# A change to a kernel

A Trainium2 kernel in raw Bass. Each change is traced through the code before it is run; then its result is given, and at the end why.

## The inputs

From the reference program:

~~~python
kernel_name = 'mk_flamingo_gated_d1_seqx_r8_43b7f8'
~~~

The reference program's inputs, by name, type and shape:

~~~text
x: float32 [32, 100, 128]
ctx_512: float32 [32, 1444, 64]
g_xattn: float32 [1]
g_ffn: float32 [1]
L0_xattn_Wq: float32 [128, 128]
L0_xattn_Wkv: float32 [256, 64]
L0_xattn_Wo: float32 [128, 128]
L0_ffn_wqkv: float32 [24, 128]
L0_ffn_w1: float32 [8, 704, 128]
L0_ffn_w2: float32 [8, 128, 352]
~~~

## The kernel

This version passes the check below. Parts that the changes do not touch are left out, as marked.

~~~python
from contextlib import ExitStack
import numpy as np
import concourse.bass as bass
from concourse import mybir
F32 = mybir.dt.float32
I32 = mybir.dt.int32
U32 = mybir.dt.uint32
BF16 = mybir.dt.bfloat16
ALU = mybir.AluOpType
ACT = mybir.ActivationFunctionType
AX = mybir.AxisListType
B, NQ, D = 32, 100, 128
NK, L = 1444, 64
H, HD = 16, 8
NP = H // 2
E, F = 8, 352
EPS = 1e-5
SCALE = HD ** -0.5
LOWEST = -3.0e38
KT = -(-NK // 128)
ROWS = H * NQ
RT = -(-ROWS // 128)
CH = [482, 482, 480]
CO = [0, 482, 964]
NC = len(CH)
SM = RT * NC
UNITS = 2 * KT
HW = ROWS // 2
PW = 2 * NQ
KPART = [0, 0, 0, 1, 1, 2]
QPART = [0, 1, 2, 0, 1, 0]
UROWS = len(KPART) * HD
KROWS = 2 * UROWS + 2
CB = 4
CT = CB * NQ
NCH = B // CB
FT = [(0, 128), (128, 128), (256, 96)]
TOK = B * NQ
LN_STEPS, RT_STEPS = 9, 26
REGION = TOK + 256
TILES = -(-2 * TOK // 128) + E - 1
SPARE = E
PEEL = 4
SLOTS = 4
assert (TILES - 1 - PEEL) % SLOTS == 0
ROW = D + 2
DMA = 16
COPIES = 2 * len(KPART)
AHEAD = 13
PLAN = [[] for _ in range(UNITS)]
# ... lines 51 to 60 left out
FIRST = [("k", 0, n) for n in range(NC)] + [("s", 0, n) for n in range(SM)] + [("k", 1, n) for n in range(NC)] \
    + [("m", 0, 0)] + [("s", 1, n) for n in range(4)] + [("v", 0, n) for n in range(NC)] \
    + [("s", 1, n) for n in range(4, AHEAD)]
ALL = "skvmoytnrc"
STEPS = [[] for _ in range(UNITS)]
# ... lines 66 to 71 left out
TAIL = [("o", B - 1), ("c", B - 2), ("y", B - 1), ("n", B - 1), ("r", B - 1), ("c", B - 1)]
def kinds_of(i):
    return "skvmt" if i == 0 else "skvmoytnr" if i == 1 else "svmoynrc" if i == B - 2 else \
        "oynrc" if i == B - 1 else ALL
def uses_of(kinds):
    return [use for units in PLAN for use in units if use[0] in kinds]
# ... lines 78 to 83 left out
PACKED = _at
FULL = TOK // 128 + 1
def key_rows(t):
    return min(128, NK - 128 * t)
def score_rows(t):
    return min(128, ROWS - 128 * t)
def build(nc, x, ctx_t, g_x, g_f, wq_t, wk_t, wv_t, wo_t, wr_t, w1_t, w2_t,
          ident, head_mask, pick_num, pick_den, rank, pack, out):
    with ExitStack() as stack:
        def sb(name, shape, dt=F32):
            return stack.enter_context(nc.sbuf_tensor(name, shape, dt))
        def sem(name):
            return stack.enter_context(nc.semaphore(name))
        xs = sb("xs", [NQ, B * D])
        q_part = sb("q_part", [128, 3, B * NQ], BF16)
        ctx = sb("ctx", [L, 2, NK])
        k_full = sb("k_full", [128, NK])
        k_rest = sb("k_rest", [128, NK])
# ... lines 102 to 110 left out
        q_block = sb("q_block", [128, 2, H, NQ], BF16)
        maxes = sb("maxes", [128, 2, RT, NC])
        neg_max = sb("neg_max", [128, RT])
        max_row = sb("max_row", [RT, 2, 128], BF16)
# ... lines 115 to 117 left out
        xn = sb("xn", [NQ, 2, CT * D // NQ])
        wq = sb("wq", [D, D])
        wk = sb("wk", [L, D])
        wv = sb("wv", [L, D])
        wo = sb("wo", [D, D])
        wr = sb("wr", [D, 3 * E])
        idn = sb("idn", [128, 128])
        hmask = sb("hmask", [128, H], BF16)
        pnum = sb("pnum", [128, 4, 128])
        pden = sb("pden", [128, 4, 128])
        rnk = sb("rnk", [NQ, E])
        g_in = sb("g_in", [NQ, 2])
        g_tanh = sb("g_tanh", [NQ, 2])
        stats = sb("stats", [NQ, B * 6])
        mean = sb("mean", [NQ, B])
# ... lines 133 to 150 left out
        rows_d = nc.dram_tensor("sorted_rows", [E * REGION + SPARE * 128, ROW], F32).ap()
        y_d = nc.dram_tensor("expert_out", [2 * TOK + (E + SPARE) * 128, D], F32).ap()
# ... lines 153 to 156 left out
        assert E * 2 * F <= half
        w2 = k_flat[:, half:half + E * len(FT) * D].rearrange("p (e t d) -> p e t d", e=E, t=len(FT))
        v_flat = v_ones[:].rearrange("p a b c d -> p (a b c d)")
        w_end = half + E * len(FT) * D
        zeros = k_flat[:, w_end:w_end + (E + SPARE) * ROW].rearrange("p (t r) -> p t r", r=ROW)
        y_in = [k_flat[0:NQ, n * B * D:(n + 1) * B * D] for n in (0, 1)]
        def const(name, rows=128):
            return packed[0:rows, PACK[name][0]:PACK[name][1]]
        past_end = k_rest[0:1, 776:776 + TILES * E].rearrange("q (s e) -> q s e", e=E)
        q_flat = q_full[:].rearrange("p a n -> p (a n)")
        is_full = q_flat[0:1, 0:E * FULL].rearrange("q (e j) -> q e j", e=E)
        partial = q_flat[0:1, 224:224 + E * E].rearrange("q (e j) -> q e j", e=E)
        e_tiles, e_end, e_jump = (q_flat[0:1, 288 + n * E:288 + (n + 1) * E] for n in range(3))
        jumped, row_of, expert_of = (q_flat[0:1, 320 + n * TILES:320 + (n + 1) * TILES] for n in range(3))
        past_jump = q_rest[:].rearrange("p a n -> p (a n)")[0:1, 0:TILES * E].rearrange("q (s e) -> q s e", e=E)
        room = [0]
        def take(cols, n):
            room[0] += cols * n
            return v_flat[:, room[0] - cols * n:room[0]].rearrange("p (n c) -> p n c", n=n)
        t_row, t_x, t_silu = take(ROW, SLOTS), take(128, 2), take(F, 2)
        t_hid, t_turn, t_y = take(F, 2), take(3 * 128, 2), take(D, SLOTS)
        ps = stack.enter_context(nc.psum_tensor("ps", [128, 8, 512], F32))
        RING, OB = 4, 7
        x_in = sem("x_in")
        const_in = sem("const_in")
        w_in = sem("w_in")
        ctx_in = [sem("ctx_in0"), sem("ctx_in1")]
        k_in = sem("k_in")
        q_in = sem("q_in")
        max_in = sem("max_in")
        cleared = sem("cleared")
        v_step = sem("v_step")
        a_step = sem("a_step")
        v_asks = sem("v_asks")
        tanh_done = sem("tanh_done")
        stats_ready = sem("stats_ready")
        xn_ready = sem("xn_ready")
        xn_turned = sem("xn_turned")
        xt_ready = sem("xt_ready")
        q_made = sem("q_made")
        q_scaled = sem("q_scaled")
        q_split = sem("q_split")
        k_made = sem("k_made")
        k_taken = sem("k_taken")
        k_parted = sem("k_parted")
# ... lines 202 to 252 left out
        t_y_out = [sem(f"t_y_out{n}") for n in range(SLOTS)]
        y_back = [sem(f"y_back{n}") for n in range(NCH)]
        added = sem("added")
        out_done = sem("out_done")
        block = stack.enter_context(nc.Block())
        def at(i, it, off):
            return i + off
        def ring_read(eng, kind, b, n):
            if kind in "st":
                eng.wait_ge(sm_taken, b * SM + n + 1)
            elif kind == "k":
                eng.wait_ge(k_taken, b * NC + n + 1)
            elif kind == "v":
                eng.wait_ge(v_taken, b * NC + n + 1)
            elif kind == "m":
                eng.wait_ge(row_ready, b * 2 + 2)
            elif kind == "o":
                eng.wait_ge(on_ready, b + 1)
            elif kind == "y":
                eng.wait_ge(y_added, b + 1)
            elif kind == "n":
                eng.wait_ge(x2_ready, b + 1)
            elif kind == "r":
                eng.wait_ge(mixed_ready, b + 1)
            else:
                eng.wait_ge(spots_ready, b + 1)
        def batches(eng, body, last=B):
            for i in range(4):
                body(i, i // 2, i % 2, kinds_of(i), kinds_of(i - 1) if i else None)
            with eng.Fori(2, B // 2 - 1) as it:
                for par in (0, 1):
                    body(it * 2 + par, it, par, ALL, ALL)
            for i in (B - 2, B - 1):
                body(i, i // 2, i % 2, kinds_of(i), kinds_of(i - 1))
        def tiles(eng, body, lag=0):
            values = {}
            for s in range(PEEL):
                body(s, s // SLOTS, s % SLOTS, s, values)
            with eng.Fori(0, (TILES - 1 - PEEL) // SLOTS) as it:
                values = {}
                for s in range(PEEL, PEEL + SLOTS):
                    body(it * SLOTS + s, it + s // SLOTS, s % SLOTS, s, values)
            values = {}
            for s in range(TILES - 1, TILES + lag):
                body(s, s // SLOTS, s % SLOTS, s, values)
        @block.sync
        def _(sp):
            step = CB * 2
            for dst, src in ((idn, ident), (wq, wq_t), (wk, wk_t)):
                sp.dma_start(dst[:], src).then_inc(const_in, DMA)
            sp.dma_start(ctx[:, 0, :], ctx_t[0]).then_inc(ctx_in[0], DMA)
            for n in range(0, B, step):
                sp.dma_start(xs[:, n * D:(n + step) * D].rearrange("q (b d) -> q b d", b=step),
                             x[n:n + step].rearrange("b q d -> q b d")).then_inc(x_in, DMA)
            sp.dma_start(ctx[:, 1, :], ctx_t[1]).then_inc(ctx_in[1], DMA)
            for dst, src in ((hmask, head_mask), (wv, wv_t), (wo, wo_t), (wr, wr_t), (rnk, rank),
                             (pnum, pick_num), (pden, pick_den), (packed, pack)):
                sp.dma_start(dst[:], src).then_inc(const_in, DMA)
            for n, g in enumerate((g_x, g_f)):
                sp.dma_start(g_in[:, n:n + 1], g.rearrange("(a b) -> a b", a=1).to_broadcast([NQ, 1])) \
                    .then_inc(const_in, DMA)
            def held(value):
                return value if isinstance(value, int) else sp.snap(sp.to_reg(value))
            def stacks(b, par, parts, tokens):
                sp.wait_ge(k_taken, parts)
                sp.wait_ge(k_parted, parts)
                for s, part in enumerate(KPART):
                    src = (k_hi[:, par, :], k_mid[:], k_lo[:])[part]
                    for u in (0, 1):
                        r = u * UROWS + s * HD
                        sp.dma_start(k_stack[r:r + HD, par, :, :], src[64 * u:64 * u + 64, :]).then_inc(k_in, DMA)
                if isinstance(b, int) and b == 0:
                    sp.wait_ge(q_split, 1)
                for s, part in enumerate(QPART):
                    for u in (0, 1):
                        r = u * UROWS + s * HD
                        dst = q_stack[r:r + HD, par, 0:ROWS].rearrange("p (h n) -> p h n", h=NP)
                        sp.dma_start(dst[:, :, u * NQ:(u + 1) * NQ],
                                     q_part[64 * u:64 * u + 64, part, bass.ds(tokens, NQ)]).then_inc(q_in, DMA)
            def max_rows(par, parts):
                sp.wait_ge(row_ready, parts)
                for n in (0, 1):
                    dst = q_stack[2 * UROWS + n:2 * UROWS + n + 1, par, :].rearrange("p (t n) -> p t n", t=RT)
                    sp.dma_start(dst, max_row[:, n, :]).then_inc(max_in, DMA)
            sp.wait_ge(cleared, 6)
            stacks(0, 0, NC, 0)
            sp.wait_ge(v_made, NC)
            max_rows(0, 2)
            sp.wait_ge(q_split, NCH)
            def body(i, it, par, kinds, before):
                if "s" not in kinds:
                    return
                units, copies, copied = held(i * UNITS), held((i + 1) * (COPIES * DMA)), held((i + 1) * (2 * DMA))
                parts, tokens, turned = held((i + 2) * NC), held((i + 1) * NQ), held((i + 2) * 2)
                if "k" in kinds:
                    src = ctx_t[bass.ds(i + 2, 1)].rearrange("a l k -> (a l) k")
                    sp.dma_start(ctx[:, par, :], src).then_inc(ctx_in[par], DMA)
                if "o" in kinds:
                    sp.wait_ge(st_made, units)
                sp.wait_ge(k_in, copies)
                sp.wait_ge(q_in, copies)
                stacks(i + 1, 1 - par, parts, tokens)
                sp.wait_ge(max_in, copied)
                sp.wait_ge(v_made, parts)
                max_rows(1 - par, turned)
# ... lines 358 to 360 left out
            sp.wait_ge(st_made, B * UNITS)
            for t, (f0, fr) in enumerate(FT):
                sp.dma_start(w2[0:fr, :, t, :], w2_t[:, f0:f0 + fr, :].rearrange("e f d -> f e d")).then_inc(w_in, DMA)
            sp.wait_ge(zeros_ready, 2)
# ... lines 365 to 371 left out
            def load_tile(s, turn, slot, step, values):
                row = sp.value_load(table[0:1, 0, bass.ds(s, 1)], min_val=0,
                                    max_val=E * REGION + (SPARE - 1) * 128)
                if not isinstance(s, int) or s >= SLOTS:
                    past = s - (SLOTS - 1)
                    past = past if isinstance(past, int) else held(past)
                    sp.wait_ge(t_x_turned, past)
                    sp.wait_ge(t_dest_ready, past)
                sp.dma_start(t_row[:, slot, :], rows_d[bass.ds(row, 128), :]).then_inc(t_row_in[slot], DMA)
            tiles(sp, load_tile)
            for slot in range(SLOTS):
                sp.wait_ge(t_y_out[slot], len(range(slot, TILES, SLOTS)) * DMA)
            for c in range(NCH):
                for n in (0, 1):
                    sp.dma_start(y_in[n][:, c * CB * D:(c + 1) * CB * D].rearrange("q (b d) -> q b d", b=CB),
                                 y_d[n * TOK + c * CT:n * TOK + (c + 1) * CT].rearrange("(b q) d -> q b d", b=CB)) \
                        .then_inc(y_back[c], DMA)
            for c in range(NCH):
                sp.wait_ge(added, 2 * c + 2)
                sp.dma_start(out[c * CB:(c + 1) * CB].rearrange("b q d -> q b d"),
                             xs[:, c * CB * D:(c + 1) * CB * D].rearrange("q (b d) -> q b d", b=CB)) \
                    .then_inc(out_done, DMA)
            sp.wait_ge(out_done, NCH * DMA)
        @block.gpsimd
        def _(pool):
            pool.memset(q_stack[:], 0.0).then_inc(cleared, 1)
            pool.memset(maxes[:], 0.0).then_inc(cleared, 1)
            pool.memset(v_ones[:, :, :, :, 2 * HD:32], 1.0).then_inc(cleared, 1)
            pool.wait_ge(cleared, 3)
            pool.memset(v_ones[:, :, KT - 1, :, :], 0.0).then_inc(cleared, 1)
            pool.wait_ge(cleared, 4)
            pool.memset(v_ones[0:key_rows(KT - 1), :, KT - 1, :, 2 * HD:32], 1.0).then_inc(cleared, 1)
            pool.memset(k_stack[2 * UROWS:KROWS, :, :, :], 1.0).then_inc(cleared, 1)
            def root(b):
                pool.wait_ge(var_ready, b + 1)
                pool.tensor_tensor(ln[:, 4:5], ln[:, 3:4], const("root", NQ), ALU.pow).then_inc(root_ready, 1)
            def scatter(dst, where, src, done):
                pool.indirect_dma_start(dst, bass.IndirectOffsetOnAxis(ap=where, axis=0), src, None) \
                    .then_inc(done, DMA)
            placed = pool.alloc_register("placed")
            pool.reg_mov(placed, 2 * 3)
            def put_rows(b, par):
                if isinstance(b, int):
                    pool.wait_ge(places_ready, 2 * (b + 1))
                else:
                    pool.wait_ge(places_ready, placed)
                    pool.reg_add(placed, placed, 2)
                for n in (0, 1):
                    scatter(rows_d, place[:, par, n:n + 1], choice[:, par, n, :], rows_out[par])
            def block_q(b, par):
                q = q_part[:, 0, bass.ds(b * NQ, NQ)]
                pool.tensor_tensor(q_block[:, par, :, :], q.unsqueeze(1).to_broadcast([128, H, NQ]),
                                   hmask[:].unsqueeze(2).to_broadcast([128, H, NQ]), ALU.mult).then_inc(block_ready, 1)
            def part_k(b, par):
                pool.wait_ge(k_taken, (b + 1) * NC)
                if not (isinstance(b, int) and b == 0):
                    pool.wait_ge(k_in, b * COPIES * DMA)
                pool.tensor_tensor(k_mid[:], k_full[:], k_hi[:, par, :], ALU.subtract).then_inc(k_parted, 1)
                pool.tensor_tensor(k_rest[:], k_full[:], k_hi[:, par, :], ALU.subtract).then_inc(k_parted, 1)
                pool.wait_ge(k_parted, b * 3 + 2)
                pool.tensor_tensor(k_lo[:], k_rest[:], k_mid[:], ALU.subtract).then_inc(k_parted, 1)
            pool.wait_ge(const_in, DMA * 13)
            part_k(0, 0)
            pool.wait_ge(q_scaled, 1)
            block_q(0, 0)
            block_q(1, 1)
            part_k(1, 1)
            pool.wait_ge(q_scaled, NCH)
            def body(i, it, par, kinds, before):
                if "k" in kinds:
                    pool.wait_ge(sm_made, (i + 1) * SM)
                    block_q(i + 2, par)
                if "n" in kinds:
                    root(i - 1)
                if "k" in kinds:
                    part_k(i + 2, par)
                if "c" in kinds:
                    put_rows(i - 2, par)
            batches(pool, body)
            pool.wait_ge(st_made, B * UNITS)
            pool.memset(zeros, 0.0).then_inc(zeros_ready, 1)
            pool.wait_ge(zeros_ready, 1)
            pool.tensor_copy(zeros[:, :, D + 1], const("spare")).then_inc(zeros_ready, 1)
            put_rows(B - 2, 0)
            pool.wait_ge(zeros_ready, 2)
            pool.wait_ge(fill_ready, 1)
            for n in range(2 * E):
                if n == E:
                    root(B - 1)
                scatter(rows_d, fill_place[:, n:n + 1], zeros[:, n % E, :], fill_out)
            pool.wait_ge(fill_out, 2 * E * DMA)
            put_rows(B - 1, 1)
            put = pool.alloc_register("put")
            pool.reg_mov(put, PEEL + 1)
            def put_tile(s, turn, slot, step, values):
                if isinstance(s, int):
                    pool.wait_ge(t_y_ready, s + 1)
                else:
                    pool.wait_ge(t_y_ready, put)
                    pool.reg_add(put, put, 1)
                scatter(y_d, t_dest[:, slot:slot + 1], t_y[:, slot, :], t_y_out[slot])
            tiles(pool, put_tile)
        @block.scalar
        def _(act):
            act.wait_ge(const_in, DMA * 13)
            act.wait_ge(cleared, 6)
            act.activation(g_tanh[:], g_in[:], ACT.Tanh).then_inc(tanh_done, 1)
            def root():
                act.wait_ge(v_asks, 1)
                act.activation(tmp[:, 3, :], tmp[:, 2, :], ACT.Sqrt).then_inc(a_step, 1)
            def take_xt(c):
                act.wait_ge(xn_turned, c + 1)
                act.activation(xt[:, c * CT:(c + 1) * CT], ps[:, c % 2, 0:CT], ACT.Copy).then_inc(xt_ready, 1)
            def take_first(uses):
                for n_use, (kind, b, n) in enumerate(uses):
                    if kind == "k":
                        take_k(b, 0, b % 2, n, RING + n_use % 3)
                    elif kind == "v":
                        take_v(b, b % 2, n, RING + n_use % 3)
            def take_q(c):
                if c >= 2:
                    act.wait_ge(q_split, c - 1)
                act.wait_ge(q_made, c + 1)
                src = ps[:, 2 + c % 2, 0:CT]
                act.activation(q_full[:, c % 2, :], src, ACT.Copy, scale=SCALE)
                act.activation(q_part[:, 0, c * CT:(c + 1) * CT], src, ACT.Copy, scale=SCALE).then_inc(q_scaled, 1)
            def take_k(b, it, par, n, bank):
                act.wait_ge(k_made, b * NC + n + 1)
                if n == 0 and not isinstance(b, int) or n == 0 and b >= 1:
                    act.wait_ge(k_parted, b * 3)
                if n == 0 and (not isinstance(b, int) or b >= 2):
                    act.wait_ge(sm_made, (b - 1) * SM)
                    act.wait_ge(k_in, (b - 1) * COPIES * DMA)
                src = ps[:, bank, 0:CH[n]]
                act.activation(k_full[:, CO[n]:CO[n] + CH[n]], src, ACT.Copy)
                act.activation(k_hi[:, par, CO[n]:CO[n] + CH[n]], src, ACT.Copy).then_inc(k_taken, 1)
            def take_v(b, par, n, bank):
                act.wait_ge(v_made, b * NC + n + 1)
                if n == 0 and (not isinstance(b, int) or b >= 2):
                    act.wait_ge(pv_done, (b - 1) * UNITS)
                full = sum(key_rows(t) == 128 for t in range(4 * n, 4 * n + 4))
                src = ps[:, bank, :].rearrange("p (t h c) -> p t h c", t=4, h=NP)
                dst = v_ones[:, par, 4 * n:4 * n + 4, :, 0:2 * HD]
                last = act.activation(dst[:, 0:full], src[:, 0:full], ACT.Copy)
                if full < 4:
                    r = key_rows(KT - 1)
                    last = act.activation(dst[0:r, full], src[0:r, full], ACT.Copy)
                last.then_inc(v_taken, 1)
            take_first(FIRST[:NC])
            root()
            for c in range(NCH):
                take_xt(c)
                if c >= 1:
                    take_q(c - 1)
            take_q(NCH - 1)
            take_first([("", 0, 0)] * NC + FIRST[NC:])
            used = [len(FIRST)]
            def copy_o(b, last=False):
                act.wait_ge(pv_done, (b + 1) * UNITS)
                if not isinstance(b, int) or b >= 1:
                    act.wait_ge(nd_made, b)
                act.activation(o_sum[:], ps[:, OB, 0:4 * NQ], ACT.Copy).then_inc(o_copied, 1)
            def take_turned(b, bank):
                act.wait_ge(x2_turned, b + 1)
                if not isinstance(b, int) or b >= 1:
                    act.wait_ge(mixed_made, b)
                act.activation(x_turned[:], ps[:, bank, 0:NQ], ACT.Copy).then_inc(x2_ready, 1)
            def take_mixed(b, bank):
                act.wait_ge(mixed_made, b + 1)
                if not isinstance(b, int) or b >= 1:
                    act.wait_ge(counted, b)
                act.activation(mixed[:], ps[0:NQ, bank, 0:3 * E], ACT.Copy).then_inc(mixed_ready, 1)
            def take_spots(b, bank):
                act.wait_ge(spots_made, b + 1)
                act.activation(spots[:], ps[:, bank, 0:2 * E], ACT.Copy).then_inc(spots_ready, 1)
            def exp_products(b):
                act.wait_ge(less_ready, b + 1)
                act.activation(outer[:, 1, :], outer[:, 0, :], ACT.Exp).then_inc(exp_ready, 1)
            def exp_ratio(b):
                act.wait_ge(diff_ready, b + 1)
                act.activation(pick[:, 3:4], pick[:, 2:3], ACT.Exp).then_inc(ratio_ready, 1)
            def body(i, it, par, kinds, before):
                for u in range(UNITS):
                    act.wait_ge(st_made, i * UNITS + u + 1)
                    if not isinstance(i, int) or i * UNITS + u >= 4:
                        act.wait_ge(pv_done, i * UNITS + u - 3)
                    r = key_rows(u // 2)
                    act.activation(probs[0:r, u % 4, :].rearrange("p (a n) -> p a n", a=2),
                                   ps[0:r, 2 * (u % 2):2 * (u % 2) + 2, 0:CT], ACT.Exp).then_inc(exp_done, 1)
                    if u == 1 and "o" in kinds:
                        copy_o(i - 1)
                    for kind, off, n in PLAN[u]:
                        if kind in kinds:
                            bank = RING + used[0] % 3
                            used[0] += 1
                            if kind == "k":
                                take_k(i + off, it, par, n, bank)
                            elif kind == "v":
                                take_v(i + off, 1 - par, n, bank)
                            elif kind == "n":
                                take_turned(i - 1, bank)
                            elif kind == "r":
                                take_mixed(i - 1, bank)
                            elif kind == "c":
                                take_spots(i - 2, bank)
                    if u == 3 and "c" in kinds:
                        exp_products(i - 2)
                    if u == 13 and "c" in kinds:
                        exp_ratio(i - 2)
# ... lines 581 to 583 left out
            exp_ratio(B - 2)
            for n_use, (kind, b) in enumerate(TAIL):
                bank = RING + (used[0] + n_use) % 3
                if kind == "n":
                    take_turned(b, bank)
# ... lines 589 to 594 left out
            def take_x(s):
                act.wait_ge(t_x_turned, s + 1)
                if not isinstance(s, int) or s >= 2:
                    act.wait_ge(t_h_made, s - 1)
                par = carried["slot"] % 2
                act.activation(t_x[:, par, :], ps[:, 6, 0:128], ACT.Copy).then_inc(t_x_ready, 1)
# ... lines 601 to 624 left out
        def _(dve):
            steps = [0]
            def step(ins):
                ins.then_inc(v_step, 1)
                steps[0] += 1
                dve.wait_ge(v_step, steps[0])
            def norm():
                dve.wait_ge(stats_ready, B)
                st = stats[:].rearrange("q (b s) -> q s b", s=6)
                step(dve.tensor_tensor(tmp[:, 0, :], st[:, 1, :], st[:, 4, :], ALU.add))
                step(dve.tensor_scalar(mean[:], tmp[:, 0, :], 0.5, None, ALU.mult))
                step(dve.tensor_tensor(tmp[:, 1, :], st[:, 1, :], st[:, 4, :], ALU.subtract))
                step(dve.tensor_tensor(tmp[:, 0, :], tmp[:, 1, :], tmp[:, 1, :], ALU.mult))
                step(dve.scalar_tensor_tensor(tmp[:, 1, :], tmp[:, 0, :], D / 4, st[:, 2, :], ALU.mult, ALU.add))
                step(dve.tensor_tensor(tmp[:, 0, :], tmp[:, 1, :], st[:, 5, :], ALU.add))
                dve.tensor_scalar(tmp[:, 2, :], tmp[:, 0, :], 1.0 / D, EPS, ALU.mult, ALU.add).then_inc(v_asks, 1)
                dve.wait_ge(a_step, 1)
                step(dve.reciprocal(tmp[:, 0, :], tmp[:, 3, :]))
                step(dve.tensor_tensor(tmp[:, 1, :], tmp[:, 0, :], tmp[:, 0, :], ALU.mult))
                step(dve.tensor_tensor(tmp[:, 3, :], tmp[:, 1, :], tmp[:, 2, :], ALU.mult))
                step(dve.tensor_scalar(tmp[:, 1, :], tmp[:, 3, :], -0.5, 1.5, ALU.mult, ALU.add))
                step(dve.tensor_tensor(rstd[:], tmp[:, 0, :], tmp[:, 1, :], ALU.mult))
            def norm_chunk(c):
                if c >= 2:
                    dve.wait_ge(xn_turned, c - 1)
                for t in range(CB):
                    b = c * CB + t
                    ins = dve.tensor_scalar(xn[:, c % 2, t * D:(t + 1) * D], xs[:, b * D:(b + 1) * D],
                                            mean[:, b:b + 1], rstd[:, b:b + 1], ALU.subtract, ALU.mult)
                ins.then_inc(xn_ready, 1)
            def split_q(c):
                of = slice(c * CT, (c + 1) * CT)
                dve.wait_ge(q_scaled, c + 1)
                full, rest = q_full[:, c % 2, :], q_rest[:, c % 2, :]
                step(dve.tensor_tensor(rest, full, q_part[:, 0, of], ALU.subtract))
                step(dve.tensor_copy(q_part[:, 1, of], rest))
                dve.tensor_tensor(q_part[:, 2, of], rest, q_part[:, 1, of], ALU.subtract).then_inc(q_split, 1)
            def statistics(b):
                dve.bn_stats(stats[:, bass.ds(b * 6, 6)], xs[:, bass.ds(b * D, D)]).then_inc(stats_ready, 1)
            dve.wait_ge(x_in, (B // CB // 2) * DMA)
            with dve.Fori(0, NCH) as c:
                for t in range(CB):
                    statistics(c * CB + t)
            norm()
            for c in range(NCH):
                norm_chunk(c)
                if c >= 2:
                    split_q(c - 2)
            split_q(NCH - 2)
            split_q(NCH - 1)
            def take_max(b, par, n, bank):
                t, c = n // NC, n % NC
                r = score_rows(t)
                dve.wait_ge(sm_made, b * SM + n + 1)
                if n == 0 and (not isinstance(b, int) or b >= 2):
                    dve.wait_ge(neg_ready, b - 1)
                dve.tensor_reduce(maxes[0:r, par, t, c:c + 1], ps[0:r, bank, 0:CH[c]], AX.X, ALU.max) \
                    .then_inc(sm_taken, 1)
            def join_max(b, par):
                dve.wait_ge(sm_taken, b * SM + SM)
                if not isinstance(b, int) or b >= 1:
                    dve.wait_ge(row_ready, b * 2)
                dve.tensor_reduce(neg_max[:], maxes[:, par, :, :], AX.X, ALU.max, negate=True).then_inc(neg_ready, 1)
            def part_max(b, bank):
                dve.wait_ge(max_turned, b + 1)
                if not isinstance(b, int) or b >= 1:
                    dve.wait_ge(max_in, b * 2 * DMA)
                dve.tensor_copy(max_row[:, 0, :], ps[0:RT, bank, 0:128]).then_inc(row_ready, 1)
                dve.wait_ge(row_ready, b * 2 + 1)
                dve.tensor_tensor(max_row[:, 1, :], ps[0:RT, bank, 0:128], max_row[:, 0, :], ALU.subtract) \
                    .then_inc(row_ready, 1)
            def divide(b, bank):
                dve.wait_ge(nd_made, b + 1)
                dve.reciprocal(den_inv[:], ps[:, bank, 0:NQ]).then_inc(inv_ready, 1)
                dve.wait_ge(inv_ready, b + 1)
                if not isinstance(b, int) or b >= 1:
                    dve.wait_ge(y_made, b)
                dve.tensor_tensor(o_norm[:], ps[:, bank, 128:128 + NQ], den_inv[:], ALU.mult).then_inc(on_ready, 1)
            def add_y(b, bank):
                dve.wait_ge(y_made, b + 1)
                row = xs[:, bass.ds(b * D, D)]
                dve.scalar_tensor_tensor(row, ps[0:NQ, bank, 0:D], g_tanh[:, 0:1], row, ALU.mult, ALU.add) \
                    .then_inc(y_added, 1)
            cube = [outer[:, n, :].rearrange("q (i j) -> q i j", i=E) for n in range(3)]
            wide = [NQ, E, E]
            def second_norm(b, turn, par, n):
                if n in (3, 4, 5, 6, 8, 9, 10):
                    dve.wait_ge(ln_step, b * LN_STEPS + {3: 2, 4: 4, 5: 5, 6: 6, 8: 7, 9: 8, 10: 9}[n])
                if n == 1:
                    dve.wait_ge(y_added, b + 1)
                    statistics(b)
                _, mean0, m2_0, _, mean1, m2_1 = (stats[:, bass.ds(b * 6 + m, 1)] for m in range(6))
                if n == 2:
# ... lines 718 to 740 left out
                elif n == 10:
                    if not isinstance(b, int) or b >= 2:
                        dve.wait_ge(rows_out[par], turn * (2 * DMA))
                    for m in (0, 1):
                        dve.tensor_scalar(choice[:, par, m, 0:D], xs[:, bass.ds(b * D, D)], ln[:, 1:2], ln[:, 7:8],
                                          ALU.subtract, ALU.mult)
                    dve.tensor_copy(choice[:, par, :, D + 1], packed[0:NQ, bass.ds(b * 2 + PACK["token"][0], 2)]) \
                        .then_inc(norm_ready, 1)
            def routing(b, par, n):
                def done(ins):
                    ins.then_inc(rt_step, 1)
                def after(steps):
                    dve.wait_ge(rt_step, b * RT_STEPS + steps)
                def best(k, values, chosen, top):
                    if k == 0:
                        done(dve.tensor_reduce(top, values, AX.X, ALU.max))
                    elif k == 1:
                        done(dve.scalar_tensor_tensor(route[:, 4, :], values, top, rnk[:], ALU.is_equal, ALU.mult))
                    elif k == 2:
                        done(dve.tensor_reduce(pick[:, 4:5], route[:, 4, :], AX.X, ALU.max))
                    else:
                        done(dve.tensor_scalar(chosen, route[:, 4, :], pick[:, 4:5], None, ALU.is_equal))
                if n == 1:
                    dve.wait_ge(mixed_ready, b + 1)
                    done(dve.tensor_tensor(cube[2], mixed[:, 0:E].unsqueeze(2).to_broadcast(wide),
                                           mixed[:, E:2 * E].unsqueeze(1).to_broadcast(wide), ALU.mult))
                elif n == 2:
                    after(1)
                    done(dve.tensor_reduce(route[:, 0, :], cube[2], AX.X, ALU.max))
                elif n == 3:
                    after(2)
                    dve.tensor_tensor(cube[0], cube[2], route[:, 0, :].unsqueeze(2).to_broadcast(wide),
                                      ALU.subtract).then_inc(less_ready, 1)
                elif n == 4:
                    dve.wait_ge(exp_ready, b + 1)
                    done(dve.tensor_reduce(route[:, 1, :], cube[1], AX.X, ALU.add))
                elif n == 5:
                    done(dve.tensor_tensor(cube[2], cube[1], mixed[:, 2 * E:].unsqueeze(1).to_broadcast(wide),
                                           ALU.mult))
                elif n == 6:
                    after(4)
                    done(dve.tensor_reduce(route[:, 2, :], cube[2], AX.X, ALU.add))
                elif n == 7:
                    done(dve.reciprocal(route[:, 3, :], route[:, 1, :]))
                elif n == 8:
                    after(6)
                    done(dve.tensor_tensor(route[:, 0, :], route[:, 2, :], route[:, 3, :], ALU.mult))
                elif n <= 12:
                    after(n - 2)
                    best(n - 9, route[:, 0, :], route[:, 1, :], pick[:, 0:1])
                elif n == 13:
                    after(11)
                    done(dve.scalar_tensor_tensor(route[:, 3, :], route[:, 1, :], LOWEST, route[:, 0, :],
                                                  ALU.mult, ALU.add))
                elif n <= 17:
# ... lines 796 to 802 left out
                elif n == 20:
                    dve.wait_ge(ratio_ready, b + 1)
                    done(dve.tensor_scalar(pick[:, 4:5], pick[:, 3:4], 1.0, None, ALU.add))
                elif n == 21:
                    after(17)
                    done(dve.reciprocal(pick[:, 5:6], pick[:, 4:5]))
                elif n == 22:
                    after(18)
                    done(dve.tensor_tensor(choice[:, par, 0, D:D + 1], pick[:, 5:6], g_tanh[:, 1:2], ALU.mult))
                elif n == 23:
                    after(19)
                    done(dve.tensor_tensor(choice[:, par, 1, D:D + 1], choice[:, par, 0, D:D + 1], pick[:, 3:4],
                                           ALU.mult))
                elif n == 24:
                    dve.wait_ge(spots_ready, b + 1)
                    done(dve.tensor_tensor(route[:, 5, :], spots[0:NQ, 0:E], run[0:NQ, :], ALU.add))
                elif n == 25:
                    after(21)
                    done(dve.tensor_tensor(run[:], run[:], spots[:, E:2 * E], ALU.add))
                elif n in (26, 27):
                    done(dve.tensor_tensor(route[:, n - 20, :], route[:, n - 25, :], route[:, 5, :], ALU.mult))
                elif n in (28, 29):
                    after(n - 5)
                    if not isinstance(b, int) or b >= 1:
                        dve.wait_ge(places_ready, 2 * b)
                    done(dve.tensor_reduce(pick[:, n - 22:n - 21], route[:, n - 22, :], AX.X, ALU.add))
                elif n in (30, 31):
                    after(n - 5)
                    dve.tensor_copy(place[:, par, n - 30:n - 29], pick[:, n - 24:n - 23]).then_inc(places_ready, 1)
            dve.wait_ge(const_in, DMA * 13)
            step(dve.tensor_copy(run[:], const("region")))
            dve.wait_ge(cleared, 6)
            dve.wait_ge(tanh_done, 1)
            used = [0]
            def bank_of(u, use, kinds):
                before = sum(k in kinds for units in PLAN[:u] for k, _, _ in units)
                return RING + (used[0] + before + [x for x in PLAN[u] if x[0] in kinds].index(use)) % 3
            def take(kind, b, par, n, bank):
                if kind in "st":
                    take_max(b, par, n, bank)
                elif kind == "m":
                    part_max(b, bank)
                elif kind == "o":
                    divide(b, bank)
                elif kind == "y":
                    add_y(b, bank)
            for n_use, (kind, b, n) in enumerate(FIRST):
                take(kind, b, b % 2, n, RING + n_use % 3)
                if kind == "s" and n == SM - 1:
                    join_max(b, b % 2)
            used[0] = len(FIRST)
            def body(i, it, par, kinds, before):
                def steps_for(chain, n):
                    if chain == "n" and "n" in kinds:
                        second_norm(i - 1, it + (par - 1) // 2, 1 - par, n)
                    elif chain == "r" and "c" in kinds:
                        routing(i - 2, par, n)
                for u in range(UNITS):
                    uses = [use for use in PLAN[u] if use[0] in kinds and use[0] not in "kvnrc"]
                    for n_use in range(max(len(uses), len(STEPS[u]))):
                        if n_use < len(uses):
                            kind, off, n = uses[n_use]
                            take(kind, i + off, (par + off) % 2, n, bank_of(u, uses[n_use], kinds))
                            if (kind, n) == (("t", 0) if "t" in kinds else ("s", SM - 1)):
                                join_max(i + 1, 1 - par)
                        if n_use < len(STEPS[u]):
                            steps_for(*STEPS[u][n_use])
                used[0] += len(uses_of(kinds))
            batches(dve, body)
            for n in ROUTE_1:
                routing(B - 2, 0, n)
            for n_use, (kind, b) in enumerate(TAIL):
                take(kind, b, b % 2, 0, RING + (used[0] + n_use) % 3)
                if kind == "c":
                    for n in ROUTE_2:
# ... lines 878 to 908 left out
            def take_dest(s, turn, slot):
                dve.wait_ge(t_row_in[slot], (turn + 1) * DMA)
                if not isinstance(s, int) or s >= SLOTS:
                    dve.wait_ge(t_y_out[slot], turn * DMA)
                step(dve.tensor_copy(t_gate[:, slot:slot + 1], t_row[:, slot, D:D + 1]))
                dve.tensor_copy(t_dest[:, slot:slot + 1], t_row[:, slot, D + 1:D + 2]).then_inc(t_dest_ready, 1)
# ... lines 915 to 929 left out
            for c in range(NCH):
                dve.wait_ge(y_back[c], 2 * DMA)
                for n in (0, 1):
                    at_ = slice(c * CB * D, (c + 1) * CB * D)
                    if n:
                        dve.wait_ge(added, 2 * c + 1)
                    dve.tensor_tensor(xs[:, at_], xs[:, at_], y_in[n][:, at_], ALU.add).then_inc(added, 1)
        @block.tensor
        def _(pe):
            def turn_chunk(c):
                pe.wait_ge(xn_ready, c + 1)
                if c >= 2:
                    pe.wait_ge(xt_ready, c - 1)
                for t in range(CB):
                    mm = pe.transpose(ps[:, c % 2, t * NQ:(t + 1) * NQ], xn[:, c % 2, t * D:(t + 1) * D],
                                      idn[0:NQ, 0:NQ])
                mm.then_inc(xn_turned, 1)
            def make_q(c):
                pe.wait_ge(xt_ready, c + 1)
                if c >= 2:
                    pe.wait_ge(q_scaled, c - 1)
                pe.matmul(ps[:, 2 + c % 2, 0:CT], wq[:], xt[:, c * CT:(c + 1) * CT], start=True, stop=True) \
                    .then_inc(q_made, 1)
            def make_k(b, it, par, n, bank):
                if n == 0:
                    pe.wait_ge(ctx_in[par], (it + 1) * DMA)
                pe.matmul(ps[:, bank, 0:CH[n]], wk[:], ctx[:, par, CO[n]:CO[n] + CH[n]], start=True, stop=True) \
                    .then_inc(k_made, 1)
            def make_v(par, n, bank):
                for t in range(4 * n, 4 * n + 4):
                    r = key_rows(t)
                    mm = pe.matmul(ps[0:r, bank, (t % 4) * D:(t % 4 + 1) * D], ctx[:, par, t * 128:t * 128 + r],
                                   wv[:], start=True, stop=True)
                mm.then_inc(v_made, 1)
            def make_scores(b, par, n, bank):
                t, c = n // NC, n % NC
                r = score_rows(t)
                if t == 0:
                    pe.wait_ge(k_taken, b * NC + c + 1)
                if n == 0:
                    pe.wait_ge(block_ready, b + 1)
                rows = q_block[:, par, :, :].rearrange("p h n -> p (h n)")[:, t * 128:t * 128 + r]
                pe.matmul(ps[0:r, bank, 0:CH[c]], rows, k_hi[:, par, CO[c]:CO[c] + CH[c]],
                          start=True, stop=True).then_inc(sm_made, 1)
            def turn_max(b, bank):
                pe.wait_ge(neg_ready, b + 1)
                pe.transpose(ps[0:RT, bank, 0:128], neg_max[:], idn[:]).then_inc(max_turned, 1)
            def gather(b, bank):
                pe.wait_ge(o_copied, b + 1)
                for pick_, at_ in ((pden, 0), (pnum, 128)):
                    for n in range(4):
                        mm = pe.matmul(ps[:, bank, at_:at_ + NQ], pick_[:, n, :], o_sum[:, n * NQ:(n + 1) * NQ],
                                       start=(n == 0), stop=(n == 3))
                mm.then_inc(nd_made, 1)
            def make_y(b, bank):
                pe.wait_ge(on_ready, b + 1)
                pe.matmul(ps[0:NQ, bank, 0:D], o_norm[:], wo[:], start=True, stop=True).then_inc(y_made, 1)
            def turn_norm(b, par, bank):
                pe.wait_ge(norm_ready, b + 1)
                pe.transpose(ps[:, bank, 0:NQ], choice[:, par, 0, 0:D], idn[0:NQ, 0:NQ]).then_inc(x2_turned, 1)
            def mix(b, bank):
                pe.wait_ge(x2_ready, b + 1)
                pe.matmul(ps[0:NQ, bank, 0:3 * E], x_turned[:], wr[:], start=True, stop=True).then_inc(mixed_made, 1)
            def count_before(b, bank):
                pe.wait_ge(counted, b + 1)
                pe.matmul(ps[:, bank, 0:E], const("before", NQ), count[:], start=True, stop=True)
                pe.matmul(ps[:, bank, E:2 * E], const("ones", NQ), count[:], start=True, stop=True) \
                    .then_inc(spots_made, 1)
            def make(kind, b, it, par, n, bank):
                if kind in "st":
                    make_scores(b, par, n, bank)
                elif kind == "k":
                    make_k(b, it, par, n, bank)
                elif kind == "v":
                    make_v(par, n, bank)
                elif kind == "m":
                    turn_max(b, bank)
                elif kind == "o":
                    gather(b, bank)
                elif kind == "y":
                    make_y(b, bank)
                elif kind == "n":
                    turn_norm(b, par, bank)
                elif kind == "r":
                    mix(b, bank)
                else:
                    count_before(b, bank)
            used = [0]
            pe.wait_ge(const_in, DMA * 13)
            for n_use, (kind, b, n) in enumerate(FIRST):
                if n_use == NC:
                    for c in range(NCH):
                        turn_chunk(c)
                        if c >= 1:
                            make_q(c - 1)
                    make_q(NCH - 1)
                if n_use >= 3:
                    ring_read(pe, *FIRST[n_use - 3])
                make(kind, b, 0, b % 2, n, RING + n_use % 3)
            used[0] = len(FIRST)
            def scores(i, par, u):
                t, half = u // 2, u % 2
                r = key_rows(t)
                if u == 0:
                    pe.wait_ge(k_in, (i + 1) * COPIES * DMA)
                    pe.wait_ge(q_in, (i + 1) * COPIES * DMA)
                    pe.wait_ge(max_in, (i + 1) * 2 * DMA)
                if not isinstance(i, int) or i * UNITS + u >= 2:
                    pe.wait_ge(exp_done, i * UNITS + u - 1)
                for n in range(4):
                    hp = 4 * half + n
                    mm = pe.matmul(ps[0:r, 2 * (u % 2) + n // 2, (n % 2) * PW:(n % 2 + 1) * PW],
                                   k_stack[0:KROWS, par, hp, t * 128:t * 128 + r],
                                   q_stack[0:KROWS, par, hp * PW:(hp + 1) * PW], start=True, stop=True)
                mm.then_inc(st_made, 1)
            def product(i, par, u):
                t, half = u // 2, u % 2
                pe.wait_ge(exp_done, i * UNITS + u + 1)
                if u == 0:
                    pe.wait_ge(v_taken, (i + 1) * NC)
                    if not isinstance(i, int) or i >= 1:
                        pe.wait_ge(o_copied, i)
                for n in range(4):
                    mm = pe.matmul(ps[32 * n:32 * n + 32, OB, half * PW:(half + 1) * PW],
                                   v_ones[:, par, t, 4 * half + n, :], probs[:, u % 4, n * PW:(n + 1) * PW],
                                   start=(u == 0), stop=(t == KT - 1), skip_group_check=True)
                mm.then_inc(pv_done, 1)
            def body(i, it, par, kinds, before):
                uses = uses_of(kinds)
                past = [(k, o - 1, n) for k, o, n in uses_of(before)[-3:]] if before else \
                    [(k, o, n) for k, o, n in FIRST[-3:]]
                line = past + uses
                if len(line) < len(past) + 1:
                    line = past
                at_use = [3]
                for u in range(UNITS):
                    scores(i, par, u)
                    if u >= 2:
                        product(i, par, u - 2)
                    elif not isinstance(i, int) or i >= 1:
                        product(i - 1, 1 - par, UNITS - 2 + u)
                    for kind, off, n in PLAN[u]:
                        if kind in kinds:
                            k_, o_, n_ = line[at_use[0] - 3]
                            ring_read(pe, k_, i + o_, n_)
                            make(kind, i + off, it + 1, par if kind in "kt" else 1 - par, n, RING + used[0] % 3)
                            at_use[0] += 1
                            used[0] += 1
# ... lines 1078 to 1080 left out
            past = [(kind, B - 1 + off) for kind, off, n in uses_of(kinds_of(B - 1))][-3:]
            for n_use, (kind, b) in enumerate(TAIL):
                before = (past + TAIL)[n_use]
                ring_read(pe, *before, 0)
                make(kind, b, 0, b % 2, 0, RING + (used[0] + n_use) % 3)
            pe.wait_ge(w_in, (1 + len(FT)) * DMA)
            pe.wait_ge(table_ready, 2)
            def expert(values, s, key):
                if key not in values:
                    values[key] = pe.value_load(table[0:1, 1, bass.ds(s, 1)], min_val=0, max_val=E - 1)
                return values[key]
            def turn_x(s, turn, slot):
                pe.wait_ge(t_row_in[slot], (turn + 1) * DMA)
                if not isinstance(s, int) or s >= 1:
                    pe.wait_ge(t_x_ready, s)
                pe.transpose(ps[:, 6, 0:128], t_row[:, slot, 0:D], idn[:]).then_inc(t_x_turned, 1)
            def pe_tile(s, turn, slot, step, values):
                par = slot % 2
# ... lines 1099 to 1130 left out
_OUT = (B, NQ, D)
def kernel(x, ctx_512, g_xattn, g_ffn, L0_xattn_Wq, L0_xattn_Wkv, L0_xattn_Wo, L0_ffn_wqkv, L0_ffn_w1, L0_ffn_w2):
    import concourse.bacc as _bacc
    from concourse.bass_utils import run_bass_kernel_spmd as _run
    def turned(a, *axes):
        return np.ascontiguousarray(np.transpose(a, axes or None))
# ... lines 1137 to 1157 left out
    pack["full"][:] = np.tile(128 * np.arange(FULL), E)
    pack["upto"][:] = np.tril(np.ones((E, E))).reshape(-1)
    x, wkv = np.asarray(x), np.asarray(L0_xattn_Wkv)
    arrays = {
# ... lines 1162 to 1175 left out
        "rank": np.tile(np.arange(E, 0, -1, dtype=np.float32), (NQ, 1)),
# ... lines 1177 to 1179 left out
    args = [nc.dram_tensor(f"in_{k}", a.shape, mybir.dt.from_np(a.dtype), kind="ExternalInput").ap()
            for k, a in arrays.items()]
    args.append(nc.dram_tensor("out", _OUT, F32, kind="ExternalOutput").ap())
# ... lines 1183 to 1186 left out
~~~

## The check

Each version is built for the chip and then run in the instruction-level simulator with its race detector on. The run must end, and the outputs must be finite and agree with the reference within bounds. A version can fail by a data race, a semaphore race, a deadlock, NaN or inf, wrong values, a read of memory that it has not written, or a refusal by the build. The simulator fills memory that was never written with NaN and refuses most reads of bytes that still belong to an earlier tile. The race detector takes semaphore waits and drains, with what follows from them, as order. Queue order serves between TensorE's matmuls and transposes, except in the row-tile case below; on another engine it does not order a compute instruction's write after an earlier compute instruction's read, whatever the distance. It also counts as data races, when nothing orders them, two engines on one PSUM bank and 32-partition quadrant, reads included; two matmuls from different row tiles of one tiling mode into one bank and quadrant; and two Pool instructions in which different Q7 cores both read or both write the same 16 partitions, the cores being counted from each operand's start partition. A wait on an engine's compute instruction covers its earlier compute instructions. Most reads of SBUF or PSUM bytes last written under another tensor's name are refused, padding included.

## Change 1, to the kernel above

~~~diff
--- before.py
+++ after.py
@@ -177,7 +177,8 @@
         t_hid, t_turn, t_y = take(F, 2), take(3 * 128, 2), take(D, SLOTS)
         ps = stack.enter_context(nc.psum_tensor("ps", [128, 8, 512], F32))
         RING, OB = 4, 7
-        x_in = sem("x_in")
+        x_in = [sem(f"x_in{n}") for n in range(4)]
+        first_in = sem("first_in")
         const_in = sem("const_in")
         w_in = sem("w_in")
         ctx_in = [sem("ctx_in0"), sem("ctx_in1")]
@@ -297,13 +298,14 @@
                 body(s, s // SLOTS, s % SLOTS, s, values)
         @block.sync
         def _(sp):
-            step = CB * 2
-            for dst, src in ((idn, ident), (wq, wq_t), (wk, wk_t)):
-                sp.dma_start(dst[:], src).then_inc(const_in, DMA)
-            sp.dma_start(ctx[:, 0, :], ctx_t[0]).then_inc(ctx_in[0], DMA)
-            for n in range(0, B, step):
-                sp.dma_start(xs[:, n * D:(n + step) * D].rearrange("q (b d) -> q b d", b=step),
-                             x[n:n + step].rearrange("b q d -> q b d")).then_inc(x_in, DMA)
+            step = B // len(x_in)
+            for n, done in enumerate(x_in):
+                if n == 1:
+                    for dst, src in ((wk, wk_t), (idn, ident), (wq, wq_t)):
+                        sp.dma_start(dst[:], src).then_inc(first_in, DMA)
+                    sp.dma_start(ctx[:, 0, :], ctx_t[0]).then_inc(ctx_in[0], DMA)
+                sp.dma_start(xs[:, n * step * D:(n + 1) * step * D].rearrange("q (b d) -> q b d", b=step),
+                             x[n * step:(n + 1) * step].rearrange("b q d -> q b d")).then_inc(done, DMA)
             sp.dma_start(ctx[:, 1, :], ctx_t[1]).then_inc(ctx_in[1], DMA)
             for dst, src in ((hmask, head_mask), (wv, wv_t), (wo, wo_t), (wr, wr_t), (rnk, rank),
                              (pnum, pick_num), (pden, pick_den), (packed, pack)):
@@ -430,7 +432,8 @@
                 pool.tensor_tensor(k_rest[:], k_full[:], k_hi[:, par, :], ALU.subtract).then_inc(k_parted, 1)
                 pool.wait_ge(k_parted, b * 3 + 2)
                 pool.tensor_tensor(k_lo[:], k_rest[:], k_mid[:], ALU.subtract).then_inc(k_parted, 1)
-            pool.wait_ge(const_in, DMA * 13)
+            pool.wait_ge(const_in, DMA * 10)
+            pool.wait_ge(cleared, 6)
             part_k(0, 0)
             pool.wait_ge(q_scaled, 1)
             block_q(0, 0)
@@ -456,7 +459,7 @@
             pool.wait_ge(zeros_ready, 2)
             pool.wait_ge(fill_ready, 1)
             for n in range(2 * E):
-                if n == E:
+                if n == 2:
                     root(B - 1)
                 scatter(rows_d, fill_place[:, n:n + 1], zeros[:, n % E, :], fill_out)
             pool.wait_ge(fill_out, 2 * E * DMA)
@@ -473,9 +476,6 @@
             tiles(pool, put_tile)
         @block.scalar
         def _(act):
-            act.wait_ge(const_in, DMA * 13)
-            act.wait_ge(cleared, 6)
-            act.activation(g_tanh[:], g_in[:], ACT.Tanh).then_inc(tanh_done, 1)
             def root():
                 act.wait_ge(v_asks, 1)
                 act.activation(tmp[:, 3, :], tmp[:, 2, :], ACT.Sqrt).then_inc(a_step, 1)
@@ -524,6 +524,9 @@
                 if c >= 1:
                     take_q(c - 1)
             take_q(NCH - 1)
+            act.wait_ge(const_in, DMA * 10)
+            act.activation(g_tanh[:], g_in[:], ACT.Tanh).then_inc(tanh_done, 1)
+            act.wait_ge(cleared, 6)
             take_first([("", 0, 0)] * NC + FIRST[NC:])
             used = [len(FIRST)]
             def copy_o(b, last=False):
@@ -661,10 +664,10 @@
                 dve.tensor_tensor(q_part[:, 2, of], rest, q_part[:, 1, of], ALU.subtract).then_inc(q_split, 1)
             def statistics(b):
                 dve.bn_stats(stats[:, bass.ds(b * 6, 6)], xs[:, bass.ds(b * D, D)]).then_inc(stats_ready, 1)
-            dve.wait_ge(x_in, (B // CB // 2) * DMA)
-            with dve.Fori(0, NCH) as c:
-                for t in range(CB):
-                    statistics(c * CB + t)
+            for n, done in enumerate(x_in):
+                dve.wait_ge(done, DMA)
+                for b in range(n * B // 4, (n + 1) * B // 4):
+                    statistics(b)
             norm()
             for c in range(NCH):
                 norm_chunk(c)
@@ -829,7 +832,7 @@
                 elif n in (30, 31):
                     after(n - 5)
                     dve.tensor_copy(place[:, par, n - 30:n - 29], pick[:, n - 24:n - 23]).then_inc(places_ready, 1)
-            dve.wait_ge(const_in, DMA * 13)
+            dve.wait_ge(const_in, DMA * 10)
             step(dve.tensor_copy(run[:], const("region")))
             dve.wait_ge(cleared, 6)
             dve.wait_ge(tanh_done, 1)
@@ -1015,7 +1018,7 @@
                 else:
                     count_before(b, bank)
             used = [0]
-            pe.wait_ge(const_in, DMA * 13)
+            pe.wait_ge(first_in, DMA * 3)
             for n_use, (kind, b, n) in enumerate(FIRST):
                 if n_use == NC:
                     for c in range(NCH):
@@ -1025,6 +1028,8 @@
                     make_q(NCH - 1)
                 if n_use >= 3:
                     ring_read(pe, *FIRST[n_use - 3])
+                if n_use == NC:
+                    pe.wait_ge(const_in, DMA * 10)
                 make(kind, b, 0, b % 2, n, RING + n_use % 3)
             used[0] = len(FIRST)
             def scores(i, par, u):
~~~

### Trace

1. The hunks, in order.
- Semaphores: `x_in` becomes four semaphores, and `first_in` is new.
- sync: the first x block is now loaded first. Then `wk`, `idn` and `wq` go on `first_in`, ctx 0 goes on `ctx_in[0]`, and the other x blocks follow.
- Pool: `const_in` target 13 becomes 10, and a `cleared` wait for 6 is added before `part_k(0, 0)`.
- Pool tail: `root(B - 1)` moves from n == 8 to n == 2 among the fill scatters.
- Act: the `const_in` wait, the `cleared` wait and the Tanh move from the top to after `take_q(NCH - 1)`.
- DVE: the `Fori` over statistics becomes a Python loop with one wait per x block. The later `const_in` target becomes 10.
- PE: the first wait becomes `first_in` at 48, and `const_in` at 160 is waited for when n_use == NC.

2. Does `const_in` still add up? After the change its DMAs are hmask, wv, wo, wr, rnk, pnum, pden and packed, which is 8, plus g_x and g_f, which makes 10. The total is 160, and every printed wait is `DMA * 10` = 160. `first_in` gets 3 × 16 = 48 and is waited for at `DMA * 3`. The Trainium skill's DMA page warns that in-flight DMAs sharing a semaphore can fill an intermediate count. Each wait here asks for the complete total, so no partial count can pass it.

3. x blocks. `step = B // len(x_in)` = 8. For n = 0, `xs[:, 0:1024]` gets x[0:8]; for n = 1, x[8:16]; for n = 3, columns 3072:4096 get x[24:32]. DVE waits 16 on `x_in[0]` and takes b in 0..7, then `x_in[1]` and 8..15, and last `x_in[3]` and 24..31. Every read lies inside the block just waited for. `stats_ready` receives 32 increments, and `norm()` waits for B = 32. The total seen by later waits is the same as from 8 × 4 loop trips. `bass.ds(b * 6, 6)` takes an integer b, as in the unrolled batches. After the four waits DVE holds all of `xs`, so `norm_chunk` and `add_y` are covered.

4. PE, first trips. At n_use 0, 1, 2 it runs `make_k(0, ..., n, bank)` with banks 4, 5, 6. It reads `wk` (`first_in`) and `ctx[:, 0]` (`ctx_in[0]` at 16). At n_use = 3 it runs `turn_chunk` with `idn` and `make_q` with `wq`, both in `first_in`. Could `wv`, `wo`, `wr`, `pnum`, `pden` or packed be read before `const_in`? `make_v`, `gather`, `make_y`, `mix` and `count_before` can come only at n_use ≥ 3, and `if n_use == NC: pe.wait_ge(const_in, DMA * 10)` stands before that `make`. The first score also reads `q_block`, which has its own `block_ready` wait. No weight is read early.

5. Act, now without an early wait. `take_first(FIRST[:NC])` waits on `k_made` 1, 2, 3, then writes `k_full` and `k_hi`. For b = 0 there is no other wait. `root()` waits for `v_asks`, and `take_xt` for `xn_turned`. `take_q` waits for `q_made` and, from c = 2, for `q_split`. None of these reads `g_in` or packed. The Tanh reads `g_in` after `const_in` at 160.

6. Does anything written before the moved `cleared` wait overlap the Pool memsets? Those cover `q_stack`, `maxes`, `v_ones` and rows 96 and 97 of `k_stack`. Act writes `k_full`, `k_hi`, `tmp`, `xt`, `q_full`, `q_part` and `g_tanh`. The declarations of `k_hi` and `xt` are left out. A shared address would be inconsistent with the original program too: the memset ones and zeros must last into the batches, while full writes to `xt` and `k_hi` came after them. The first Act write to `v_ones`, in `take_v`, comes in `take_first(... FIRST[NC:])`, after `act.wait_ge(cleared, 6)`.

7. Which orders came through Act's early wait? PE reads `v_ones` through `v_taken`, issued after Act's `cleared` wait. sync waits `cleared` 6 itself before `stacks(0, ...)`, so `k_in`, `q_in` and `max_in` carry the stack memsets to PE. DVE waits `cleared` 6 before the first `take_max`, which writes `maxes`.

Pool needs care. The last memset starts at partition 96, so core 0 writes partitions 96 to 111, while in `part_k` core 6 writes them in other buffers. Formerly `k_taken` implied `cleared` 6. Now `pool.wait_ge(cleared, 6)` gives it directly, before `part_k(0, 0)`. Six memsets increment `cleared`, with waits at 3 and 4 between, so 6 is reached by Pool's own earlier instructions.

8. Can the moved Tanh close a cycle? DVE waits for `tanh_done` only after `split_q(NCH - 1)`. Act reaches the Tanh after `take_q(7)`, which needs `q_split` ≥ 6 and `q_made` 8. `q_split` 6 comes from `split_q(5)`, issued after `norm_chunk(7)`. That chunk needs `xn_turned` 6. PE's `turn_chunk(7)` needs `xt_ready` 6, and `make_q(7)` needs `xt_ready` 8 and `q_scaled` 6. Each lies earlier in its own stream. Then `split_q(6)` and `split_q(7)` take `q_scaled` 7 and 8, both posted by Act before its `const_in` wait.

Pool meanwhile runs `part_k(0, 0)` once `k_taken` is 3, then `block_q(0, 0)` after `q_scaled` 1. `part_k(1, 1)` waits for `k_taken` 6, from Act's second `take_first`, whose first k waits for `k_parted` 3, already posted. DMA issue waits on nothing until `cleared` 6. No ring forms.

9. Is `tanh_done` still ahead of every use of `g_tanh`? `add_y` and routing step 22 are on DVE, reached after `dve.wait_ge(tanh_done, 1)`. `norm` and `split_q` do not use it.

10. Pool tail. `root(B - 1)` waits for `var_ready` 32. It now has 2 scatters issued ahead of it instead of 8. Could DVE's `var_ready` depend on the later ones? The only printed wait on their semaphore is Pool's own `fill_out` wait at 256, still after all 16. `fill_ready` is waited for before the loop in both versions. The DVE tail lines that post it are left out, and no printed line makes step B - 1 of the norm follow the fills. `root` touches `ln` and packed, while the scatters read `zeros` and `fill_place`, so no bytes are shared. This reorder closes on the printed lines.

11. Scope and resources. `step` in the sync block is used only for x. `done` in the DVE loop is separate from the local `done` of `routing`. Semaphores grow by 4 against the 256 on the core, of which some are reserved. SBUF does not grow. No new operand kinds appear; `bn_stats` has the same shapes.

12. Weighing. Every count matches, and each removed wait is replaced where something rested on it. The riskiest new access is Pool's first `part_k` after the cross-core memset at partition 96, closed by the added `pool.wait_ge(cleared, 6)`. Next comes PE's first read of `wv`, closed by the wait at n_use == NC. What remains open is an omitted line that might still use the old `x_in` or the count 13. The forecast is a pass.

Verdict before the run: it passes the check (chance of passing: 91 in 100).

### Result

The version passed the check.

## Why change 1 passed

A near version failed with a data race:

~~~text
RaceCondition: Serialization hazard (Pool instruction with Q7 core 0 writing SBUF partitions 96-111 then Pool instruction with Q7 core 6 writing SBUF partitions 96-111): the earlier instruction is Pool instruction #10 and engine Pool is only synchronized with Pool instructions through #8 when the current instruction issues; two Q7 cores both reading, or both writing, the same 16 SBUF partitions at the same time can corrupt data and hang the Pool engine (seen on trn2 hardware). Make the Pool engine wait for the earlier instruction's completion before it issues the current one.
Earlier instruction:
[cut]
~~~

From that version to this one:

~~~diff
--- before.py
+++ after.py
@@ -434,4 +434,5 @@
                 pool.tensor_tensor(k_lo[:], k_rest[:], k_mid[:], ALU.subtract).then_inc(k_parted, 1)
             pool.wait_ge(const_in, DMA * 10)
+            pool.wait_ge(cleared, 6)
             part_k(0, 0)
             pool.wait_ge(q_scaled, 1)
~~~

The most fragile place is Pool's start. Its last memset writes `k_stack[2 * UROWS:KROWS, :, :, :]`, which is partitions 96 and 97. Cores are counted from the operand's start, so core 0 does that write. The first `part_k` operation starts at partition 0 over 128 partitions, so core 6 writes 96-111. The buffers differ, yet both cores write the same 16 partitions.

Before the change, Act waited for `cleared` 6 ahead of its first `take_k`, so Pool's `k_taken` wait in `part_k` also ordered the memsets. The change moves Act's wait behind `take_q(NCH - 1)` and puts `pool.wait_ge(cleared, 6)` before `part_k(0, 0)`. The six memsets supply exactly 6.

The near version lacks only that line. Its message names core 0 writing 96-111, then core 6 writing 96-111, with Pool instruction #10 not yet waited for. The operands are cut, so the pair is likely the `k_stack` memset and the first `ALU.subtract` into `k_mid`. The deciding rule is the check's and the message's. The Trainium skill's GPSIMD page supports its base: consecutive Pool instructions are no barrier between cores.

The trace in hindsight. The forecast was right. Step 7 decided it: it found the core 0 against core 6 overlap, the order once inherited through `k_taken`, and the added wait that replaces it. The recount agrees: ten `const_in` DMAs give 160, three `first_in` DMAs give 48, the x blocks hold 8 batches each, and `var_ready` must reach 32. Step 6 argued about `k_hi` and `xt` without their declarations, and step 10 rested partly on left-out DVE tail lines. The pass settles step 12's doubt about an omitted use of the old `x_in` or the count 13. In the simulator it also bears out the moved `root(B - 1)`; chip behaviour was not run.

To carry over. When a wait is moved later on one engine, list the other engines that inherited order from it through a later semaphore. On Pool, compare the cores of neighbouring instructions from each operand's start partition, even when the buffers differ.
